# A change to a kernel

A Trainium2 kernel in raw Bass. Each change is traced through the code before it is run; then its result is given, and at the end why.

## The inputs

The reference program's inputs, by name, type and shape:

~~~text
x: float32 [16, 100, 128]
ctx_768: float32 [16, 1444, 96]
L0_attn_wq: float32 [128, 128]
L0_attn_wk: float32 [128, 128]
L0_attn_wv: float32 [128, 128]
L0_xattn_Wq: float32 [128, 1024]
L0_xattn_Wk: float32 [96, 1024]
L0_xattn_Wv: float32 [96, 1024]
L0_xattn_Wo: float32 [1024, 128]
L0_xattn_bo: float32 [128]
L0_ffn_ternary_weight: int32 [128, 128]
L0_ffn_bias: float32 [128]
L0_ffn_act_scale: float32 []
~~~

## The kernel

This version passes the check below. Parts that the changes do not touch are left out, as marked.

~~~python
from contextlib import ExitStack
import concourse.bass as bass
from concourse import mybir
COPIES = [(0, 36, "hi"), (0, 28, "lo"), (0, 36, "hi"), (28, 8, "lo")]
LOW_AT = 64
def decoder_layer(nc, x_in, ctx_in, ctx_last_in, ctxT_in, wself_in, wqT_in, wkT_in, wvT_in, wo_in, bo_in,
                  tern_in, fbias_in, ascale_in, cos_in, sin_in, last_in, out):
    F32, F32R, I32 = mybir.dt.float32, mybir.dt.float32r, mybir.dt.int32
    ALU, ACT, AX = mybir.AluOpType, mybir.ActivationFunctionType, mybir.AxisListType
    B, S, D = x_in.shape
    NK, DC = ctx_in.shape[1:]
    DH, H, _ = wqT_in.shape
    T = B * S
    P = nc.NUM_PARTITIONS
    Q = H * S
    NCH = -(-NK // P)
    FULL = NK // P
    REST = NK - FULL * P
    ROWS = sum(keys for _, keys, _ in COPIES)
    NT = FULL * P + ROWS
    BLK = 4 * S
    PAIR = 2 * BLK
    NP = Q // PAIR
    STEPS = NP * NCH
    LAG = 2
    RING = 3
    QT = -(-Q // P)
    FIRST = -(-PAIR // P)
    PIECES = 3
    PW = 482
    PAT = [0, PW, NK - PW]
    QB = H // 4
    PARTS = 4
    EPS = 1e-5
    MAGIC = 1.5 * 2.0 ** 23
    QMAX = 127.0
    FLT_MAX = 3.4028234663852886e38
    LOOPED = B - 4
    assert STEPS % RING == 0 and STEPS % 2 == 0 and Q % PAIR == 0 and BLK <= 512
    assert sum(keys for _, keys, kind in COPIES if kind == "lo") == REST and ROWS <= P
    assert LOW_AT == sum(keys for _, keys, _ in COPIES[:2]) and COPIES[0][1] == COPIES[2][1] == REST
    with ExitStack() as stack:
        def sb(name, shape, dt=F32):
            return stack.enter_context(nc.sbuf_tensor(name, shape, dt))
        def two(name, shape, dt=F32):
            return [sb(f"{name}{i}", shape, dt) for i in range(2)]
        def sem(name):
            return stack.enter_context(nc.semaphore(name))
        X = sb("X", [S, B, D])
        M = sb("M", [D, H, DC])
        G = sb("G", [DC, H, D])
# ... lines 52 to 70 left out
        cT_lo = two("cT_lo", [DC, NCH * P], F32R)
        cN_hi = two("cN_hi", [P, NCH, DC + 2], F32R)
        cN_lo = two("cN_lo", [P, FULL, DC], F32R)
        last_hi = sb("last_hi", [ROWS, DC], F32R)
        last = sb("last", [P, 2])
        cT_raw = sb("cT_raw", [DC, NT])
        cN_raw = sb("cN_raw", [P, NCH, DC])
        pr_hi = sb("pr_hi", [P, RING, PAIR], F32R)
        pr_lo = sb("pr_lo", [P, RING, PAIR], F32R)
        maxes = sb("maxes", [P, QT, PIECES])
        negmax = sb("negmax", [P, QT])
        negmaxT = sb("negmaxT", [QT, P], F32R)
        sums = sb("sums", [H, S])
        rsums = sb("rsums", [H, S])
        o_sb = sb("o_sb", [DC + 1, Q])
        rrow = sb("rrow", [1, Q])
        rball = sb("rball", [DC, Q])
        st1, st2, st3 = (sb(f"st{i}", [S, 6]) for i in (1, 2, 3))
        mv1, mv2, mv3 = (sb(f"mv{i}", [S, 2]) for i in (1, 2, 3))
        ve1, ve2, ve3 = (sb(f"ve{i}", [S, 1]) for i in (1, 2, 3))
        rs1, rs2, rs3 = (sb(f"rs{i}", [S, 1]) for i in (1, 2, 3))
        xn1 = two("xn1", [S, D])
        xnT = two("xnT", [D, S])
        rt = sb("rt", [D, 2, S])
        rt2 = sb("rt2", [D, 2, S])
        qk = two("qk", [D, 2, S])
        V = two("V", [S, D])
        sc = two("sc", [S, S])
        nsmax = two("nsmax", [S, 1])
        ssum = two("ssum", [S, 1])
        rT = sb("rT", [S, H])
        acc = sb("acc", [S, D])
        rsum = two("rsum", [S, 1])
# ... lines 104 to 113 left out
        banks = stack.enter_context(nc.psum_tensor("banks", [P, 8, 512], F32))
        ST, OUT, MISC = 0, 4, 6
        block = stack.enter_context(nc.Block())
        x_in_s, x_rest_s = sem("x_in_s"), sem("x_rest_s")
        self_in_s = sem("self_in_s")
        last_in_s = sem("last_in_s")
        wqk_in_s, wvo_in_s = sem("wqk_in_s"), sem("wvo_in_s")
        ffn_in_s = sem("ffn_in_s")
        ctx_in_s = sem("ctx_in_s")
        row_a_in_s = sem("row_a_in_s")
        row_in_s = sem("row_in_s")
        sums_in_s = sem("sums_in_s")
        rrow_in_s = sem("rrow_in_s")
        out_s = sem("out_s")
        const_s = sem("const_s")
        mg_ready = sem("mg_ready")
        st_ready = sem("st_ready")
        pv_done = sem("pv_done")
        misc_ready = sem("misc_ready")
        max0_ready = sem("max0_ready")
        m_done, g_done = sem("m_done"), sem("g_done")
        hi_done, exp_done = sem("hi_done"), sem("exp_done")
        o_evac = sem("o_evac")
        qhi_done = sem("qhi_done")
        cThi_done, cNhi_done = sem("cThi_done"), sem("cNhi_done")
        sexp_done = sem("sexp_done")
        vchain = sem("vchain")
        lo_done = sem("lo_done")
        misc_free = sem("misc_free")
        max0_done = sem("max0_done")
        last_done = sem("last_done")
# ... lines 145 to 149 left out
        wffn_done = sem("wffn_done")
        pchain = sem("pchain")
        cTlo_done, cNlo_done, on_done = sem("cTlo_done"), sem("cNlo_done"), sem("on_done")
        rstd_done = [sem(f"rstd{i}_done") for i in (1, 2, 3)]
        x1b_done, x2b_done = sem("x1b_done"), sem("x2b_done")
        def at_least(eng, s, value):
            if not isinstance(value, int) or value > 0:
                eng.wait_ge(s, value)
        SELF = ("T1", "QK", "V", "S", "PT", "AO", "T2")
        START = [("T1", 0), ("T1", 1), ("QK", 0), ("V", 0), ("QK", 1), ("V", 1), ("S", 0), ("S", 1),
                 ("PT", 0), ("PT", 1), ("AO", 0), ("T2", 0)] + [("q", j) for j in range(QB)] + [
                 ("AO", 1), ("T2", 1), ("negmax_a", 0)]
        NSTART = len(START)
        INPUT = {"QK": ("T1",), "V": ("T1",), "AO": ("PT",), "q": ("T2",), "F": ("T3",)}
        GBANKS = [OUT, OUT + 1, MISC, MISC + 1]
        BETWEEN = {0: ("q", 2), 1: ("q", 3), 2: ("AO", 1), 4: ("T2", 1)}
        MAXES = [0, 2, 1, 1, 1, 2, 2, 3, 2, 3, 2, 2, 1, 4, 2, 1, 2, 1, 2, 2, 3]
        MAX_END = len(MAXES)
        AT = {s: [] for s in range(STEPS)}
# ... lines 169 to 179 left out
        LATE = ("q", "y")
# ... lines 181 to 192 left out
        TAIL = [("sums", 1), ("yh", 2), ("yh", 3), ("T3", 0), ("F", 0)]
        def present(b, away, what=None):
            if away == 0:
                return isinstance(b, int) and b == (0 if what in BATCH_0 else B - 1)
            return not isinstance(b, int) or 0 <= b + away < B
        def length(b):
            return sum(present(b, away, what) for items in AT.values() for what, _, away in items)
        FULLBODY = sum(away != 0 for items in AT.values() for _, _, away in items)
        assert FULLBODY % 2 == 0
        def base(b):
            if isinstance(b, int):
                return NSTART + sum(length(i) for i in range(b))
            return NSTART + length(0) - FULLBODY + b * FULLBODY
        def body_uses(b):
            k, found = 0, []
            parity = base(b if isinstance(b, int) else 1)
            for items in AT.values():
                found.append([])
                for what, j, away in items:
                    if present(b, away, what):
                        found[-1].append((what, j, away, base(b) + k, MISC + (parity + k) % 2))
                        k += 1
            return found
        def use_of(b, wanted):
            return next(use for step in body_uses(b) for what, _, _, use, _ in step if what == wanted)
        def batches(eng, body):
            body(0, 0)
            with eng.Fori(0, LOOPED // 2) as i:
                for h in (0, 1):
                    body(i * 2 + (1 + h), 1 - h)
            for b in range(LOOPED + 1, B):
                body(b, b % 2)
        def chunk(s):
            return (s + FULL) % NCH
        def qtile(t):
            return min(t * P, Q - P)
        class Order:
            def __init__(self, eng, s, each):
                self.eng, self.s, self.each = eng, s, each
                self.count = 0
                self.at = 0
                self.looped = False
            def enter(self, b):
                if isinstance(b, int):
                    if b == LOOPED + 1:
                        self.count += LOOPED * self.each
                    else:
                        self.count += self.at
                    self.base = self.count
                else:
                    if not self.looped:
                        self.count += self.at
                        self.looped = True
# ... lines 246 to 249 left out
            def mark(self, ins):
                ins.then_inc(self.s, 1)
                self.at += 1
            def wait(self):
                self.eng.wait_ge(self.s, self.base + self.at)
            def link(self, ins):
                self.mark(ins)
                self.wait()
        @block.sync
        def _(sp):
# ... lines 260 to 265 left out
            def load_ctx(n):
                sp.dma_start(cT_raw[:, :], ctxT_in[n, :, :]).then_inc(ctx_in_s, 16)
                sp.dma_start(cN_raw[:, 0:FULL, :],
                             ctx_in[n, 0:FULL * P, :].rearrange("(p j) d -> p j d", j=FULL)).then_inc(ctx_in_s, 16)
                sp.dma_start(cN_raw[0:ROWS, FULL, :], ctx_last_in[n, :, :]).then_inc(ctx_in_s, 16)
            load_ctx(0)
            for dst, src in ((bo_bc[:, :], bo_in.rearrange("(a d) -> a d", a=1).to_broadcast([S, D])),
                             (fb_bc[:, :], fbias_in.rearrange("(a d) -> a d", a=1).to_broadcast([S, D])),
                             (tern[:, :], tern_in), (scl[:, 0:1], ascale_in.to_broadcast([S, 1]))):
                sp.dma_start(dst, src).then_inc(ffn_in_s, 16)
            for dst, src in ((wvT, wvT_in), (wo, wo_in)):
                sp.dma_start(dst[:, :, :], src).then_inc(wvo_in_s, 16)
            sp.dma_start(X[:, 2:B, :], x_in[2:B, :, :].rearrange("b s d -> s b d")).then_inc(x_rest_s, 16)
            def split_done(n):
                sp.wait_ge(cThi_done, 2 * (n + 1))
                sp.wait_ge(cNhi_done, n + 1)
                sp.wait_ge(cTlo_done, n + 1)
                sp.wait_ge(cNlo_done, n + 1)
                sp.wait_ge(last_done, n + 1)
            def move_negmax(n, par, use, first=0):
                sp.wait_ge(misc_free, use + 1)
                full = Q // P
                sp.dma_start(q_hi[par][DC:DC + 1, first * P:full * P].bitcast(F32),
                             negmaxT[0:full - first, :].bitcast(F32)).then_inc(row_in_s, 16)
                sp.dma_start(q_hi[par][DC:DC + 1, full * P:Q].bitcast(F32),
                             negmaxT[full - first:QT - first, P - (Q - full * P):P].bitcast(F32)).then_inc(row_in_s, 16)
            def move_sums(n):
                sp.wait_ge(o_evac, NP * (n + 1))
                sp.dma_start(sums[:, :], o_sb[DC:DC + 1, :].rearrange("p (h s) -> p h s", h=H)).then_inc(sums_in_s, 16)
                sp.wait_ge(recip_done, n + 1)
                sp.dma_start(rrow[:, :].rearrange("p (h s) -> p h s", h=H), rsums[:, :]).then_inc(rrow_in_s, 16)
            def store(n, par, use):
                sp.wait_ge(misc_free, use + 1)
                sp.dma_start(out[n, :, :], result[par][:, :]).then_inc(out_s, 16)
            split_done(0)
            load_ctx(1)
            sp.wait_ge(misc_free, NSTART)
            sp.dma_start(q_hi[0][DC:DC + 1, 0:FIRST * P].bitcast(F32),
                         negmaxT[0:FIRST, :].bitcast(F32)).then_inc(row_a_in_s, 16)
            def body(b, par):
                ahead = b + 2 if isinstance(b, int) else sp.snap(b + 2)
                before = b - 1 if isinstance(b, int) else sp.snap(b - 1)
                if present(b, 0, "negmax_b"):
                    move_negmax(0, 0, use_of(0, "negmax_b"), FIRST)
                if present(b, -1):
                    move_sums(b - 1)
                if present(b, 2):
                    split_done(b + 1)
                    load_ctx(ahead)
                if present(b, -1):
                    store(before, 1 - par, use_of(b, "F"))
                if present(b, 1):
                    move_negmax(b + 1, 1 - par, use_of(b, "negmax"))
            batches(sp, body)
            store(B - 1, 1, base(B) + TAIL.index(("F", 0)))
            sp.wait_ge(out_s, 16 * B)
        NCONST = 4 + 2 * 6
        @block.gpsimd
        def _(pool):
            nc.gpsimd.memset(ident[:, :], 0.0).then_inc(pchain, 1)
            nc.gpsimd.memset(mask[:, :], 0.0).then_inc(pchain, 1)
            pool.wait_ge(pchain, 2)
            nc.gpsimd.affine_select(out=ident[:, :], in_=ident[:, :], compare_op=ALU.not_equal, fill=1.0,
                                    base=0, pattern=[[-1, P]], channel_multiplier=1).then_inc(const_s, 1)
            nc.gpsimd.affine_select(out=mask[:, :], in_=mask[:, :], compare_op=ALU.is_ge, fill=-FLT_MAX,
                                    base=0, pattern=[[-1, S]], channel_multiplier=1).then_inc(const_s, 1)
            nc.gpsimd.memset(eps[:, :], EPS).then_inc(const_s, 1)
            nc.gpsimd.memset(minus_half[:, :], -0.5).then_inc(const_s, 1)
            made = [4]
            pool.wait_ge(const_s, 4)
            def constant(view, value):
                nc.gpsimd.memset(view.bitcast(F32), value).then_inc(const_s, 1)
                made[0] += 1
                pool.wait_ge(const_s, made[0])
            def padding(i):
                constant(cT_hi[i][:, NT:NCH * P], 0.0)
                constant(cT_lo[i][:, NT:NCH * P], 0.0)
                constant(cN_hi[i][:, FULL, :], 0.0)
                constant(cT_hi[i][DC:DC + 1, 0:NT], 1.0)
                constant(cN_hi[i][:, 0:FULL, DC:DC + 2], 1.0)
                pool.wait_ge(last_in_s, 16)
                nc.gpsimd.tensor_copy(cN_hi[i][:, FULL, DC:DC + 1], last[:, 1:2]).then_inc(const_s, 1)
                made[0] += 1
                pool.wait_ge(const_s, made[0])
            order = Order(pool, pchain, 4)
            order.count = 2
            order.base = 2
            def power(i, n, ve, mv, rs):
                pool.wait_ge(stats_done[i], n + 1)
                order.link(nc.gpsimd.tensor_tensor(out=ve[:, :], in0=mv[:, 1:2], in1=eps[:, :], op=ALU.add))
                nc.gpsimd.tensor_tensor(out=rs[:, :], in0=ve[:, :], in1=minus_half[:, :],
                                        op=ALU.pow).then_inc(rstd_done[i], 1)
            def residual(n, par):
                nc.gpsimd.tensor_tensor(out=X[:, bass.ds(n, 1), :].rearrange("p a d -> p (a d)"), in0=x1[par][:, :], in1=bo_bc[:, :],
                                        op=ALU.add).then_inc(x1b_done, 1)
            def split_T(n, par, rows_in=0):
                pool.wait_ge(cThi_done, 2 * (n + 1))
                at_least(pool, st_ready, (n - 1) * STEPS)
                half = NT // 2
                nc.gpsimd.tensor_tensor(out=cT_lo[par][:, 0:half], in0=cT_raw[:, 0:half],
                                        in1=cT_hi[par][0:DC, 0:half].bitcast(F32), op=ALU.subtract)
                at_least(pool, rrow_in_s, rows_in * 16)
                nc.gpsimd.tensor_tensor(out=cT_lo[par][:, half:NT], in0=cT_raw[:, half:NT],
                                        in1=cT_hi[par][0:DC, half:NT].bitcast(F32), op=ALU.subtract).then_inc(cTlo_done, 1)
            def split_N(n, par):
                pool.wait_ge(cNhi_done, n + 1)
                at_least(pool, pv_done, (n - 1) * STEPS)
                nc.gpsimd.tensor_tensor(out=cN_lo[par][:, :, :], in0=cN_raw[:, 0:FULL, :],
                                        in1=cN_hi[par][:, 0:FULL, 0:DC].bitcast(F32), op=ALU.subtract).then_inc(cNlo_done, 1)
            def normalize(n):
                if isinstance(n, int):
                    pool.wait_ge(rrow_in_s, (n + 1) * 16)
                order.link(nc.gpsimd.partition_broadcast(rball[:, :], rrow[:, :]))
                nc.gpsimd.tensor_tensor(out=o_sb[0:DC, :], in0=o_sb[0:DC, :], in1=rball[:, :],
                                        op=ALU.mult).then_inc(on_done, 1)
            def ffn_input(n):
                power(2, n, ve3, mv3, rs3)
                nc.gpsimd.tensor_tensor(out=x2b[:, :], in0=x2[:, :], in1=fb_bc[:, :], op=ALU.add).then_inc(x2b_done, 1)
            for n in (0, 1):
                power(0, n, ve1, mv1, rs1)
            padding(0)
            pool.wait_ge(ffn_in_s, 16 * 4)
            power(1, 0, ve2, mv2, rs2)
            residual(0, 0)
            split_T(0, 0)
            power(1, 1, ve2, mv2, rs2)
            residual(1, 1)
            split_N(0, 0)
            padding(1)
            def body(b, par):
                order.enter(b)
                if present(b, 2):
                    power(0, b + 2, ve1, mv1, rs1)
                if present(b, 1):
                    split_T(b + 1, 1 - par, b if present(b, -1) else 0)
                if present(b, -1):
                    normalize(b - 1)
                if present(b, 1):
                    split_N(b + 1, 1 - par)
                if present(b, 2):
                    power(1, b + 2, ve2, mv2, rs2)
                    residual(b + 2, par)
                if present(b, -1):
                    ffn_input(b - 1)
            batches(pool, body)
            order.enter(B)
            ffn_input(B - 1)
        @block.scalar
        def _(act):
            def self_exp(n, par):
                act.wait_ge(smax_done, n + 1)
                nc.scalar.activation(sc[par][:, :], sc[par][:, :], ACT.Exp, bias=nsmax[par][:, :],
                                     accum_out=ssum[par][:, :]).then_inc(sexp_done, 1)
            def high_N(n, par, part):
                if part == 0:
                    act.wait_ge(ctx_in_s, (n + 1) * 48)
                    at_least(act, pv_done, (n - 1) * STEPS)
                if part < PARTS - 1:
                    chunks = slice(part * FULL // (PARTS - 1), (part + 1) * FULL // (PARTS - 1))
                    nc.scalar.activation(cN_hi[par][:, chunks, 0:DC], cN_raw[:, chunks, :], ACT.Copy)
                else:
                    nc.scalar.activation(last_hi[:, :], cN_raw[0:ROWS, FULL, :], ACT.Copy).then_inc(cNhi_done, 1)
            def high_q(n, par, j, use, bank):
                act.wait_ge(misc_ready, use + 1)
                nc.scalar.activation(q_hi[par][0:DC, j * BLK:(j + 1) * BLK], banks[0:DC, bank, 0:BLK],
                                     ACT.Copy).then_inc(qhi_done, 1)
            def evacuate(n, pair, y_use=None):
                act.wait_ge(pv_done, n * STEPS + (pair + 1) * NCH)
                if y_use is not None:
                    act.wait_ge(misc_ready, y_use + 1)
                nc.scalar.activation(o_sb[:, pair * PAIR:(pair + 1) * PAIR].rearrange("p (a q) -> p a q", a=2),
                                     banks[0:DC + 1, OUT:OUT + 2, 0:BLK], ACT.Copy).then_inc(o_evac, 1)
            def g_bank(j):
                act.wait_ge(mg_ready, 5 + j)
                nc.scalar.activation(G[:, 4 * j:4 * j + 4, :],
                                     banks[0:DC, GBANKS[j], :].rearrange("p (h d) -> p h d", h=4),
                                     ACT.Copy).then_inc(g_done, 1)
            for j in range(4):
                if 1 <= j <= 2:
                    self_exp(j - 1, j - 1)
                act.wait_ge(mg_ready, j + 1)
                nc.scalar.activation(M[:, 4 * j:4 * j + 4, :],
                                     banks[:, j, 0:4 * DC].rearrange("p (h d) -> p h d", h=4),
                                     ACT.Copy).then_inc(m_done, 1)
            act.wait_ge(const_s, NCONST // 2 + 2)
            for j in range(QB):
                k = START.index(("q", j))
# ... lines 453 to 458 left out
            g_bank(3)
            act.wait_ge(const_s, NCONST)
            def body(b, par):
                at = body_uses(b)
                for s in range(STEPS):
                    n = b * STEPS + s
                    pair = banks[:, ST + 2 * (s % 2):ST + 2 * (s % 2) + 2, 0:BLK]
                    act.wait_ge(st_ready, n + 1)
                    at_least(act, pv_done, n - RING + 1)
                    nc.scalar.activation(pr_hi[:, s % RING, :].rearrange("p (a q) -> p a q", a=2), pair, ACT.Exp,
                                         scale=float(DH) ** -0.5).then_inc(hi_done, 1)
                    nc.scalar.activation(pair, pair, ACT.Exp, scale=float(DH) ** -0.5).then_inc(exp_done, 1)
                    if s == LAG - 1 and present(b, -1):
                        evacuate(b - 1, NP - 1)
                    if s == NCH + LAG - 1:
                        evacuate(b, 0, use_of(b, "y") if present(b, -1) else None)
                    for what, j, away, use, bank in at[s]:
                        if what == "q":
                            high_q(b + 1, 1 - par, j, use, bank)
                    if present(b, 1) and 3 <= s < 3 + PARTS:
                        high_N(b + 1, 1 - par, s - 3)
                    if s == 6 and present(b, 2):
                        self_exp(b + 2, par)
            batches(act, body)
            evacuate(B - 1, NP - 1)
        @block.vector
        def _(dve):
            order = Order(dve, vchain, 10)
            order.base = 0
            link = order.link
            def stats(st, x):
                order.mark(nc.vector.bn_stats(st[:, :], x))
            def aggregate(i, st, mv):
                nc.vector.bn_aggr(mv[:, :], st[:, :]).then_inc(stats_done[i], 1)
            def normalized(i, n, dst, x, mv, rs, done):
                dve.wait_ge(rstd_done[i], n + 1)
                return nc.vector.tensor_scalar(dst, x, mv[:, 0:1], rs[:, :], ALU.subtract, ALU.mult).then_inc(done, 1)
            def row(n):
                return X[:, bass.ds(n, 1), :].rearrange("p a d -> p (a d)")
            def consume(n, par, what, j, use, bank):
                dve.wait_ge(misc_ready, use + 1)
                here = banks[:, bank, :]
                if what == "q":
                    dve.wait_ge(qhi_done, n * QB + j + 1)
                    nc.vector.tensor_tensor(q_lo[par][:, j * BLK:(j + 1) * BLK], here[0:DC, 0:BLK],
                                            q_hi[par][0:DC, j * BLK:(j + 1) * BLK].bitcast(F32),
                                            ALU.subtract).then_inc(misc_free, 1)
                elif what == "max":
# ... lines 507 to 526 left out
                elif what == "negmax":
                    at_least(dve, row_in_s, n * 32)
                    nc.vector.tensor_copy(negmaxT[:, :], here[0:QT, 0:P]).then_inc(misc_free, 1)
                elif what == "T1":
                    nc.vector.tensor_copy(xnT[par][:, :], here[:, 0:S]).then_inc(misc_free, 1)
                elif what == "QK":
                    v = here[:, 0:4 * S].rearrange("p (a m s) -> p a m s", a=2, m=2)
                    at_least(dve, rope_done, n)
                    order.mark(nc.vector.tensor_tensor(rt[:, :, :], v[:, :, 0, :],
                                                       cosT[:, :].unsqueeze(1).to_broadcast([D, 2, S]), ALU.mult))
                    nc.vector.tensor_tensor(rt2[:, :, :], v[:, :, 1, :],
                                            sinT[:, :].unsqueeze(1).to_broadcast([D, 2, S]),
                                            ALU.mult).then_inc(misc_free, 1)
                    dve.wait_ge(misc_free, use + 1)
                    order.wait()
                    nc.vector.tensor_tensor(qk[par][:, :, :], rt[:, :, :], rt2[:, :, :], ALU.add).then_inc(rope_done, 1)
                elif what == "V":
                    nc.vector.tensor_copy(V[par][:, :], here[0:S, 0:D]).then_inc(misc_free, 1)
                elif what == "S":
                    nc.vector.scalar_tensor_tensor(out=sc[par][:, :], in0=here[0:S, 0:S], scalar=float(D) ** -0.5,
                                                   in1=mask[:, :], op0=ALU.mult, op1=ALU.add).then_inc(misc_free, 1)
                    dve.wait_ge(misc_free, use + 1)
                    nc.vector.tensor_reduce(nsmax[par][:, :], sc[par][:, :], AX.X, ALU.max,
# ... lines 550 to 554 left out
                elif what == "AO":
                    order.wait()
                    nc.vector.scalar_tensor_tensor(out=x1[par][:, :], in0=here[0:S, 0:D], scalar=rsum[par][:, :],
                                                   in1=row(n), op0=ALU.mult, op1=ALU.add).then_inc(misc_free, 1)
                    dve.wait_ge(misc_free, use + 1)
                    stats(st2, x1[par][:, :])
                elif what == "T2":
                    nc.vector.tensor_copy(x2T[par][:, :], here[:, 0:S]).then_inc(misc_free, 1)
                elif what == "y":
                    dve.wait_ge(x1b_done, n + 1)
                    nc.vector.tensor_tensor(x2[:, :], here[0:S, 0:D], row(n), ALU.add).then_inc(misc_free, 1)
                    dve.wait_ge(misc_free, use + 1)
                    stats(st3, x2[:, :])
# ... lines 568 to 589 left out
            def quantize(part):
                if part == 0:
                    order.wait()
                    link(nc.vector.tensor_scalar(xneg[:, :], xq[:, :], scl[:, 3:4], 0.0, ALU.mult, ALU.min))
                    link(nc.vector.tensor_scalar(xq[:, :], xq[:, :], scl[:, 3:4], 0.0, ALU.mult, ALU.max))
                elif part == 1:
                    link(nc.vector.scalar_tensor_tensor(out=xq[:, :], in0=xq[:, :], scalar=QMAX, in1=xneg[:, :],
                                                        op0=ALU.min, op1=ALU.add))
                    link(nc.vector.tensor_scalar(xq[:, :], xq[:, :], -QMAX, MAGIC, ALU.max, ALU.add))
                else:
                    nc.vector.tensor_scalar(xq[:, :], xq[:, :], MAGIC, scl[:, 2:3], ALU.subtract,
                                            ALU.mult).then_inc(xd_done, 1)
            def high_T(n, par, half):
                if half == 0:
                    dve.wait_ge(ctx_in_s, (n + 1) * 48)
                    at_least(dve, st_ready, (n - 1) * STEPS)
                keys = slice(half * NT // 2, (half + 1) * NT // 2)
                nc.vector.tensor_copy(cT_hi[par][0:DC, keys], cT_raw[:, keys]).then_inc(cThi_done, 1)
            def last_chunk(n, par):
                dve.wait_ge(cNhi_done, n + 1)
                nc.vector.scalar_tensor_tensor(out=cN_hi[par][0:ROWS, FULL, 0:DC], in0=last_hi[:, :].bitcast(F32),
                                               scalar=last[0:ROWS, 0:1], in1=cN_raw[0:ROWS, FULL, :],
                                               op0=ALU.mult, op1=ALU.add).then_inc(last_done, 1)
            def normalize3(n):
                dve.wait_ge(rstd_done[2], n + 1)
                order.mark(nc.vector.tensor_scalar(xq[:, :], x2[:, :], mv3[:, 0:1], rs3[:, :], ALU.subtract, ALU.mult))
            def start(what, n):
                k = START.index((what, n))
                if what == "q":
                    consume(0, 0, what, n, k, MISC + k % 2)
                else:
                    consume(n, n, what, 0, k, MISC + k % 2)
            dve.wait_ge(x_in_s, 16)
            for n in (0, 1):
# ... lines 624 to 626 left out
                stats(st1, X[:, n, :])
                order.wait()
                aggregate(0, st1, mv1)
                normalized(0, n, xn1[n][:, :], X[:, n, :], mv1, rs1, xn1_done)
# ... lines 631 to 638 left out
            for what, n in START[8:10]:
                start(what, n)
            order.wait()
            start("AO", 0)
            order.wait()
            aggregate(1, st2, mv2)
            normalized(1, 0, xn2[0][:, :], x1[0][:, :], mv2, rs2, xn2_done)
            for use in (("T2", 0), ("q", 0), ("q", 1)):
                start(*use)
            for t in range(FIRST):
# ... lines 649 to 651 left out
                if t in BETWEEN:
                    start(*BETWEEN[t])
                    if BETWEEN[t] == ("AO", 1):
                        order.wait()
                        dve.wait_ge(xn2_done, 1)
                        aggregate(1, st2, mv2)
# ... lines 658 to 662 left out
            nc.vector.tensor_scalar(negmax[:, 0:FIRST], maxes[:, 0:FIRST, 0], -1.0, None,
                                    ALU.mult).then_inc(negmax_a_done, 1)
            start("negmax_a", 0)
            dve.wait_ge(ffn_in_s, 16 * 4)
            nc.vector.tensor_scalar(wffn[:, :], tern[:, :], 1.0, None, ALU.subtract).then_inc(wffn_done, 1)
            link(nc.vector.tensor_scalar(scl[:, 1:2], scl[:, 0:1], 0.0, None, ALU.mult))
            link(nc.vector.tensor_scalar(scl[:, 3:4], scl[:, 0:1], 1e-5, scl[:, 1:2], ALU.max, ALU.add))
# ... lines 670 to 673 left out
            def body(b, par):
                at = body_uses(b)
                order.enter(b)
                for s in range(STEPS):
                    n = b * STEPS + s
                    whats = [what for what, *_ in at[s]]
                    if s == 0 and present(b, 1):
                        high_T(b + 1, 1 - par, 0)
                        high_T(b + 1, 1 - par, 1)
                    if present(b, 2):
                        if s == 0:
                            stats(st1, row(b + 2))
                        if s == 2:
                            normalized(0, b + 2, xn1[par][:, :], row(b + 2), mv1, rs1, xn1_done)
                        if s == 13:
                            normalized(1, b + 2, xn2[par][:, :], x1[par][:, :], mv2, rs2, xn2_done)
                    if present(b, -1):
                        if s == 15:
                            normalize3(b - 1)
                        if 16 <= s <= 18:
                            quantize(s - 16)
                    for what, j, away, use, bank in at[s]:
                        if what not in LATE:
                            consume(b + away, par if away % 2 == 0 else 1 - par, what, j, use, bank)
                    y_before = s > 0 and "y" in [what for what, *_ in at[s - 1]]
                    if s == 0 or "AO" in whats or y_before:
                        order.wait()
                    dve.wait_ge(exp_done, n + 1)
                    dve.wait_ge(hi_done, n + 1)
                    at_least(dve, pv_done, n - RING + 1)
                    if chunk(s) < FULL:
                        low, rows = pr_lo, slice(0, P)
                    else:
                        low, rows = pr_hi, slice(LOW_AT, LOW_AT + REST)
                    slot = ST + 2 * (s % 2)
                    nc.vector.tensor_tensor(low[rows, s % RING, :].rearrange("p (a q) -> p a q", a=2),
                                            banks[rows, slot:slot + 2, 0:BLK],
                                            pr_hi[rows, s % RING, :].bitcast(F32).rearrange("p (a q) -> p a q", a=2),
                                            ALU.subtract).then_inc(lo_done, 1)
                    if s == 10 and present(b, 1):
                        last_chunk(b + 1, 1 - par)
                    if s == 0 and present(b, 2):
                        aggregate(0, st1, mv1)
                    if "AO" in whats:
                        aggregate(1, st2, mv2)
                    if y_before:
                        aggregate(2, st3, mv3)
                    if s == 3 and present(b, -1):
                        dve.wait_ge(sums_in_s, b * 16)
                        nc.vector.reciprocal(rsums[:, :], sums[:, :]).then_inc(recip_done, 1)
                    for what, j, away, use, bank in at[s]:
                        if what in LATE:
                            consume(b + away, par if away % 2 == 0 else 1 - par, what, j, use, bank)
            batches(dve, body)
            order.enter(B)
            for k, (what, j) in enumerate(TAIL):
                if what == "T3":
                    order.wait()
                    aggregate(2, st3, mv3)
                    normalize3(B - 1)
                    for part in range(3):
                        quantize(part)
                consume(B - 1, 1, what, j, base(B) + k, MISC + (base(B) + k) % 2)
        @block.tensor
        def _(pe):
            def fill(n, par, what, j, use, bank, behind):
                if behind in INPUT.get(what, ()):
                    pe.wait_ge(misc_free, use)
                else:
                    at_least(pe, misc_free, use - 1)
                here = banks[:, bank, :]
                if what == "q":
                    for i in range(4):
                        h = 4 * j + i
                        mm = nc.tensor.matmul(here[0:DC, i * S:(i + 1) * S], M[:, h, :], x2T[par][:, :],
                                              start=True, stop=True)
                elif what == "max":
                    t, p = divmod(j, PIECES)
                    if j == 0:
                        pe.wait_ge(cThi_done, 2 * (n + 1))
                    bank_of = [(qtile(i) + P - 1) // BLK for i in range(QT)]
                    if p == 0 and (t == 0 or bank_of[t] > bank_of[t - 1]):
                        pe.wait_ge(qhi_done, n * QB + bank_of[t] + 1)
                    mm = nc.tensor.matmul(here[:, 0:PW], q_hi[par][0:DC, qtile(t):qtile(t) + P],
                                          cT_hi[par][0:DC, PAT[p]:PAT[p] + PW], start=True, stop=True)
                elif what == "max_b":
                    t, p = divmod(j, PIECES)
                    mm = nc.tensor.matmul(here[:, 0:PW], q_hi[par][0:DC, qtile(t):qtile(t) + P],
                                          cT_hi[par][0:DC, PAT[p]:PAT[p] + PW], start=True, stop=True)
                elif what == "negmax_a":
                    pe.wait_ge(negmax_a_done, 1)
                    mm = nc.tensor.transpose(here[0:FIRST, 0:P], negmax[:, 0:FIRST], ident[:, :])
                elif what == "negmax_b":
                    pe.wait_ge(negmax_done, 1)
                    mm = nc.tensor.transpose(here[0:QT - FIRST, 0:P], negmax[:, FIRST:QT], ident[:, :])
                elif what == "negmax":
                    pe.wait_ge(negmax_done, n + 1)
                    mm = nc.tensor.transpose(here[0:QT, 0:P], negmax[:, :], ident[:, :])
                elif what == "T1":
                    pe.wait_ge(xn1_done, n + 1)
                    mm = nc.tensor.transpose(here[:, 0:S], xn1[par][:, :], ident[0:S, 0:S])
                elif what == "QK":
                    for m in range(4):
                        mm = nc.tensor.matmul(here[:, m * S:(m + 1) * S], wself[:, m, :], xnT[par][:, :],
                                              start=True, stop=True)
                elif what == "V":
                    mm = nc.tensor.matmul(here[0:S, 0:D], xnT[par][:, :], wself[:, 4, :], start=True, stop=True)
                elif what == "S":
                    pe.wait_ge(rope_done, n + 1)
                    mm = nc.tensor.matmul(here[0:S, 0:S], qk[par][:, 0, :], qk[par][:, 1, :], start=True, stop=True)
                elif what == "PT":
                    pe.wait_ge(sexp_done, n + 1)
                    mm = nc.tensor.transpose(here[0:S, 0:S], sc[par][:, :], ident[0:S, 0:S])
                elif what == "AO":
                    mm = nc.tensor.matmul(here[0:S, 0:D], prT[par][:, :], V[par][:, :], start=True, stop=True)
                elif what == "T2":
                    pe.wait_ge(xn2_done, n + 1)
                    mm = nc.tensor.transpose(here[:, 0:S], xn2[par][:, :], ident[0:S, 0:S])
                elif what == "y":
                    pe.wait_ge(on_done, n + 1)
                    for h in range(H):
                        mm = nc.tensor.matmul(here[0:S, 0:D], o_sb[0:DC, h * S:(h + 1) * S], G[:, h, :],
                                              start=(h == 0), stop=(h == H - 1))
                elif what == "sums":
                    pe.wait_ge(o_evac, n * NP + j + 1)
                    for i in range(H // NP):
                        q0 = (j * H // NP + i) * S
                        mm = nc.tensor.matmul(here[0:S, i:i + 1], o_sb[DC:DC + 1, q0:q0 + S],
                                              cT_hi[par][DC:DC + 1, 0:1].bitcast(F32), start=True, stop=True)
                elif what == "yh":
                    for i in range(4):
                        h = 4 * j + i
                        mm = nc.tensor.matmul(here[0:S, i * D:(i + 1) * D], o_sb[0:DC, h * S:(h + 1) * S], G[:, h, :],
                                              start=True, stop=True)
                elif what == "T3":
                    pe.wait_ge(xd_done, n + 1)
                    mm = nc.tensor.transpose(here[:, 0:S], xq[:, :], ident[0:S, 0:S])
                elif what == "F":
                    if isinstance(n, int):
                        pe.wait_ge(wffn_done, 1)
                    mm = nc.tensor.matmul(here[0:S, 0:D], xdT[:, :], wffn[:, :], start=True, stop=True)
                mm.then_inc(misc_ready, 1)
            def start(what, n):
                k = START.index((what, n))
                behind = START[k - 1][0] if k else None
                if what == "q":
                    fill(0, 0, what, n, k, MISC + k % 2, behind)
                else:
                    fill(n, n, what, 0, k, MISC + k % 2, behind)
            def m_bank(j):
                for i in range(4):
                    mm = nc.tensor.matmul(banks[:, j, i * DC:(i + 1) * DC], wqT[:, 4 * j + i, :],
                                          wkT[:, 4 * j + i, :], start=True, stop=True)
                mm.then_inc(mg_ready, 1)
            def g_bank(j):
                if j == 0:
                    pe.wait_ge(wvo_in_s, 32)
                if j == 2:
                    pe.wait_ge(misc_free, NSTART - 1)
                for i in range(4):
                    mm = nc.tensor.matmul(banks[0:DC, GBANKS[j], i * D:(i + 1) * D], wvT[:, 4 * j + i, :],
                                          wo[:, 4 * j + i, :], start=True, stop=True)
                mm.then_inc(mg_ready, 1)
# ... lines 837 to 856 left out
            for t in range(FIRST):
                pe.wait_ge(qhi_done, (qtile(t) + P - 1) // BLK + 1)
                at_least(pe, max0_done, t - 1)
                for p in range(PIECES):
# ... lines 861 to 863 left out
                if t == 0:
                    g_bank(1)
                    pe.wait_ge(g_done, 2)
                if t in BETWEEN:
                    start(*BETWEEN[t])
                elif t >= FIRST - 2:
                    g_bank(t - FIRST + 4)
            pe.wait_ge(g_done, 4)
            start("negmax_a", 0)
            pe.wait_ge(max0_done, FIRST)
# ... lines 874 to 926 left out
            def body(b, par):
                at = body_uses(b)
                behind = None
                for s in range(STEPS):
                    slots = 6
                    for i in range(6):
                        if i < 3:
                            scores(b, par, s, i)
                        elif s >= LAG:
                            values(b, par, s - LAG, i - 3)
                        elif present(b, -1):
                            values(b - 1, 1 - par, STEPS + s - LAG, i - 3)
                        for what, j, away, use, bank in at[s][i * len(at[s]) // slots:(i + 1) * len(at[s]) // slots]:
                            fill(b + away, par if away % 2 == 0 else 1 - par, what, j, use, bank, behind)
                            behind = what
# ... lines 942 to 947 left out
def kernel(x, ctx_768, L0_attn_wq, L0_attn_wk, L0_attn_wv, L0_xattn_Wq, L0_xattn_Wk, L0_xattn_Wv,
# ... lines 949 to 952 left out
    B, S, D = x.shape
    NK, DC = ctx_768.shape[1:]
    DH = 64
    H = L0_xattn_Wq.shape[1] // DH
    P = 128
    full = NK // P
    ctx = np.asarray(ctx_768)
    rows = np.concatenate([full * P + first + np.arange(keys) for first, keys, _ in COPIES])
# ... lines 961 to 966 left out
    order = np.concatenate([np.arange(0, D, 2), np.arange(1, D, 2)])
# ... lines 968 to 974 left out
    def by_head(w):
        return np.asarray(w).reshape(w.shape[0], H, DH).transpose(2, 1, 0)
# ... lines 977 to 986 left out
    for name, a in named.items():
        a = np.ascontiguousarray(a)
        arrays["in_" + name] = a
        args.append(nc.dram_tensor("in_" + name, a.shape, mybir.dt.from_np(a.dtype), kind="ExternalInput").ap())
    args.append(nc.dram_tensor("out", (B, S, D), mybir.dt.float32, kind="ExternalOutput").ap())
# ... lines 992 to 995 left out
~~~

## The check

Each version is built for the chip and then run in the instruction-level simulator with its race detector on. The run must end, and the outputs must be finite and agree with the reference within bounds. A version can fail by a data race, a semaphore race, a deadlock, NaN or inf, wrong values, a read of memory that it has not written, or a refusal by the build. The simulator fills memory that was never written with NaN and refuses most reads of bytes that still belong to an earlier tile.

## Change 1, to the kernel above

~~~diff
--- before.py
+++ after.py
@@ -3,6 +3,8 @@
 from concourse import mybir
 COPIES = [(0, 36, "hi"), (0, 28, "lo"), (0, 36, "hi"), (28, 8, "lo")]
 LOW_AT = 64
+STACKED = [(0, 0, 96, 0, 0), (1, 0, 32, 0, 96), (1, 32, 64, 1, 0), (2, 0, 64, 1, 64), (2, 64, 32, 2, 0),
+           (3, 0, 96, 2, 32)]
 def decoder_layer(nc, x_in, ctx_in, ctx_last_in, ctxT_in, wself_in, wqT_in, wkT_in, wvT_in, wo_in, bo_in,
                   tern_in, fbias_in, ascale_in, cos_in, sin_in, last_in, out):
     F32, F32R, I32 = mybir.dt.float32, mybir.dt.float32r, mybir.dt.int32
@@ -30,6 +32,7 @@
     PW = 482
     PAT = [0, PW, NK - PW]
     QB = H // 4
+    KB = 4 * DC // P
     PARTS = 4
     EPS = 1e-5
     MAGIC = 1.5 * 2.0 ** 23
@@ -83,8 +86,10 @@
         sums = sb("sums", [H, S])
         rsums = sb("rsums", [H, S])
         o_sb = sb("o_sb", [DC + 1, Q])
-        rrow = sb("rrow", [1, Q])
-        rball = sb("rball", [DC, Q])
+        rrow = nc.dram_tensor("rrow", [Q], F32).ap()
+        G_st = sb("G_st", [P, KB, 4, D])
+        o_st = sb("o_st", [P, KB, BLK])
+        r_st = sb("r_st", [P, KB, BLK])
         st1, st2, st3 = (sb(f"st{i}", [S, 6]) for i in (1, 2, 3))
         mv1, mv2, mv3 = (sb(f"mv{i}", [S, 2]) for i in (1, 2, 3))
         ve1, ve2, ve3 = (sb(f"ve{i}", [S, 1]) for i in (1, 2, 3))
@@ -126,6 +131,7 @@
         rrow_in_s = sem("rrow_in_s")
         out_s = sem("out_s")
         const_s = sem("const_s")
+        gst_in_s, ost_in_s, rst_in_s = sem("gst_in_s"), sem("ost_in_s"), sem("rst_in_s")
         mg_ready = sem("mg_ready")
         st_ready = sem("st_ready")
         pv_done = sem("pv_done")
@@ -289,11 +295,20 @@
                              negmaxT[0:full - first, :].bitcast(F32)).then_inc(row_in_s, 16)
                 sp.dma_start(q_hi[par][DC:DC + 1, full * P:Q].bitcast(F32),
                              negmaxT[full - first:QT - first, P - (Q - full * P):P].bitcast(F32)).then_inc(row_in_s, 16)
-            def move_sums(n):
+            def move_sums(n, y_use):
                 sp.wait_ge(o_evac, NP * (n + 1))
                 sp.dma_start(sums[:, :], o_sb[DC:DC + 1, :].rearrange("p (h s) -> p h s", h=H)).then_inc(sums_in_s, 16)
+                if y_use is not None:
+                    sp.wait_ge(misc_ready, y_use + 1)
+                for i, row, rows, k, to in STACKED:
+                    sp.dma_start(o_st[to:to + rows, k, :],
+                                 o_sb[row:row + rows, i * BLK:(i + 1) * BLK]).then_inc(ost_in_s, 16)
                 sp.wait_ge(recip_done, n + 1)
-                sp.dma_start(rrow[:, :].rearrange("p (h s) -> p h s", h=H), rsums[:, :]).then_inc(rrow_in_s, 16)
+                sp.dma_start(rrow.rearrange("(h s) -> h s", h=H), rsums[:, :]).then_inc(rrow_in_s, 16)
+                sp.wait_ge(rrow_in_s, (n + 1) * 16)
+                for i, row, rows, k, to in STACKED:
+                    sp.dma_start(r_st[to:to + rows, k, :],
+                                 rrow[i * BLK:(i + 1) * BLK].rearrange("(a q) -> a q", a=1).to_broadcast([rows, BLK])).then_inc(rst_in_s, 16)
             def store(n, par, use):
                 sp.wait_ge(misc_free, use + 1)
                 sp.dma_start(out[n, :, :], result[par][:, :]).then_inc(out_s, 16)
@@ -302,13 +317,16 @@
             sp.wait_ge(misc_free, NSTART)
             sp.dma_start(q_hi[0][DC:DC + 1, 0:FIRST * P].bitcast(F32),
                          negmaxT[0:FIRST, :].bitcast(F32)).then_inc(row_a_in_s, 16)
+            sp.wait_ge(g_done, 4)
+            for i, row, rows, k, to in STACKED:
+                sp.dma_start(G_st[to:to + rows, k, :, :], G[row:row + rows, 4 * i:4 * i + 4, :]).then_inc(gst_in_s, 16)
             def body(b, par):
                 ahead = b + 2 if isinstance(b, int) else sp.snap(b + 2)
                 before = b - 1 if isinstance(b, int) else sp.snap(b - 1)
                 if present(b, 0, "negmax_b"):
                     move_negmax(0, 0, use_of(0, "negmax_b"), FIRST)
                 if present(b, -1):
-                    move_sums(b - 1)
+                    move_sums(b - 1, use_of(b - 1, "y") if present(b, -2) else None)
                 if present(b, 2):
                     split_done(b + 1)
                     load_ctx(ahead)
@@ -347,7 +365,7 @@
                 nc.gpsimd.tensor_copy(cN_hi[i][:, FULL, DC:DC + 1], last[:, 1:2]).then_inc(const_s, 1)
                 made[0] += 1
                 pool.wait_ge(const_s, made[0])
-            order = Order(pool, pchain, 4)
+            order = Order(pool, pchain, 3)
             order.count = 2
             order.base = 2
             def power(i, n, ve, mv, rs):
@@ -373,10 +391,9 @@
                 nc.gpsimd.tensor_tensor(out=cN_lo[par][:, :, :], in0=cN_raw[:, 0:FULL, :],
                                         in1=cN_hi[par][:, 0:FULL, 0:DC].bitcast(F32), op=ALU.subtract).then_inc(cNlo_done, 1)
             def normalize(n):
-                if isinstance(n, int):
-                    pool.wait_ge(rrow_in_s, (n + 1) * 16)
-                order.link(nc.gpsimd.partition_broadcast(rball[:, :], rrow[:, :]))
-                nc.gpsimd.tensor_tensor(out=o_sb[0:DC, :], in0=o_sb[0:DC, :], in1=rball[:, :],
+                pool.wait_ge(ost_in_s, (n + 1) * 16 * len(STACKED))
+                pool.wait_ge(rst_in_s, (n + 1) * 16 * len(STACKED))
+                nc.gpsimd.tensor_tensor(out=o_st[:, :, :], in0=o_st[:, :, :], in1=r_st[:, :, :],
                                         op=ALU.mult).then_inc(on_done, 1)
             def ffn_input(n):
                 power(2, n, ve3, mv3, rs3)
@@ -429,10 +446,10 @@
                 act.wait_ge(misc_ready, use + 1)
                 nc.scalar.activation(q_hi[par][0:DC, j * BLK:(j + 1) * BLK], banks[0:DC, bank, 0:BLK],
                                      ACT.Copy).then_inc(qhi_done, 1)
-            def evacuate(n, pair, y_use=None):
+            def evacuate(n, pair):
                 act.wait_ge(pv_done, n * STEPS + (pair + 1) * NCH)
-                if y_use is not None:
-                    act.wait_ge(misc_ready, y_use + 1)
+                if pair == 0:
+                    at_least(act, ost_in_s, n * 16 * len(STACKED))
                 nc.scalar.activation(o_sb[:, pair * PAIR:(pair + 1) * PAIR].rearrange("p (a q) -> p a q", a=2),
                                      banks[0:DC + 1, OUT:OUT + 2, 0:BLK], ACT.Copy).then_inc(o_evac, 1)
             def g_bank(j):
@@ -471,7 +488,7 @@
                     if s == LAG - 1 and present(b, -1):
                         evacuate(b - 1, NP - 1)
                     if s == NCH + LAG - 1:
-                        evacuate(b, 0, use_of(b, "y") if present(b, -1) else None)
+                        evacuate(b, 0)
                     for what, j, away, use, bank in at[s]:
                         if what == "q":
                             high_q(b + 1, 1 - par, j, use, bank)
@@ -791,9 +808,12 @@
                     mm = nc.tensor.transpose(here[:, 0:S], xn2[par][:, :], ident[0:S, 0:S])
                 elif what == "y":
                     pe.wait_ge(on_done, n + 1)
-                    for h in range(H):
-                        mm = nc.tensor.matmul(here[0:S, 0:D], o_sb[0:DC, h * S:(h + 1) * S], G[:, h, :],
-                                              start=(h == 0), stop=(h == H - 1))
+                    if isinstance(n, int):
+                        pe.wait_ge(gst_in_s, 16 * len(STACKED))
+                    for h in range(4):
+                        for k in range(KB):
+                            mm = nc.tensor.matmul(here[0:S, 0:D], o_st[:, k, h * S:(h + 1) * S], G_st[:, k, h, :],
+                                                  start=(h == 0 and k == 0), stop=(h == 3 and k == KB - 1))
                 elif what == "sums":
                     pe.wait_ge(o_evac, n * NP + j + 1)
                     for i in range(H // NP):
~~~

### Trace

**Step 1. Hunks in order.**
- `STACKED` gives six tuples (group, first row, rows, k, partition). `KB = 4 * DC // P`.
- SBUF `rrow` becomes a DRAM tensor `[Q]`. `rball` goes. `G_st`, `o_st` and `r_st` are added on 128 partitions.
- Semaphores `gst_in_s`, `ost_in_s`, `rst_in_s` are added.
- `move_sums` gains a `misc_ready` wait, six DMAs `o_sb`→`o_st`, a `rrow_in_s` wait and six DMAs `rrow`→`r_st`.
- SP waits `g_done` 4 and issues six DMAs `G`→`G_st` before body 0.
- Pool `Order` goes from 4 to 3. `normalize` multiplies `o_st` by `r_st`, and the broadcast and the `rrow_in_s` wait go.
- `evacuate` loses its y wait and gains an `ost_in_s` wait for pair 0.
- `y` becomes 12 matmuls over `o_st` and `G_st`, with a `gst_in_s` wait under `isinstance(n, int)`.

**Step 2. Shapes.** Four G banks give H=16, and `STACKED` implies DC=96. PW=482 and REST=36 fit NK=1444, FULL=11, NCH=12. `MAXES` sums to 39, so QT=13, which S=100 fits: Q=1600, BLK=400, PAIR=800, NP=2, STEPS=24. KB = 384/128 = 3.

**Step 3. Does the stack cover every partition once?** k=0: 0..96 from group 0, 96..128 from group 1 rows 0..32. k=1: 0..64 from group 1 rows 32..96, 64..128 from group 2 rows 0..64. k=2: 0..32 from group 2 rows 64..96, 32..128 from group 3. All 384 rows appear once, so no NaN row is left. `G_st` takes the same tuples with heads `4*i:4*i+4`, so matmul (h, k) pairs head 4i+h on both sides, and 12 matmuls sum all 16 heads. Start is set only on (0,0) and stop only on (3,2). `r_st` takes `rrow[i*400:(i+1)*400]`, matching the group's columns. Values are right.

**Step 4. Operands and space.** Both matmul operands start at partition 0 with K=128, output [100,128] fp32 in one bank. Pool touches SBUF only. DMAs keep partitions in dim 0. The `to_broadcast` form matches the `bo_bc` load. SBUF changes by 6144+4800+4800−12800 = +2944 bytes per partition. Declarations are partly left out, so the total cannot be formed, and the growth is small.

**Step 5. Pool link count.** A full body calls `power` three times, one link each. The link in `normalize` is gone, so 3 is correct.

**Step 6. May `o_st` be overwritten while y reads it?** In body b, `move_sums(b - 1, use_of(b - 1, "y") ...)` waits for the y of batch b−2, filled in body b−1. The last of its matmuls carries `mm.then_inc(misc_ready, 1)`. At b=1 in the loop `present(b, -2)` is true; the value is NSTART + length(0) − FULLBODY + k + 1, a count from body 0 or earlier. The preceding `o_evac` wait of 2 comes later in the program, so no hang. At b=LOOPED+1 the integer form gives the same numbering. The write is ordered.

**Step 7. `r_st` and DRAM `rrow` reuse.** The y of batch n−1 waited `on_done` n, and Pool waited `rst_in_s` n·96 before that multiply. The SP wait on y therefore also covers the old reads of `rrow` and of `r_st`. The read of `rrow` after its write is closed by `sp.wait_ge(rrow_in_s, (n + 1) * 16)`.

**Step 8. The y wait removed from `evacuate`.** It formerly protected `o_sb` against y, the Pool multiply and the sums DMA. y and the multiply now use `o_st`. Stacked reads are covered by `at_least(act, ost_in_s, n * 16 * len(STACKED))`: at n=b this means batches 0..b−1. What about the sums DMA, whose completion issue order does not give? DVE waits `sums_in_s` b·16 at s=3, before its later `lo_done` and `misc_free` increments. PE fills in later steps wait for those `misc_free` counts before the step that yields `pv_done` b·24+12. `values` is left out, but the printed `misc_free` chain orders it where fills are present. For the last batch `o_sb` is still read by `sums` and `yh`, unchanged.

**Step 9. Deadlock?** ACT at s=13 of body b needs the stacked DMAs. These need `o_evac` 2b, given at s=1, and an old y. `rrow` needs `recip_done` from s=3. Pool's `split_T` needs `rrow_in_s` b·16, sent before SP waits `split_done`. `g_done` 4 is already reached at `misc_free` NSTART, because PE waits it before `negmax_a`. No cycle appears.

**Step 10. Who orders `G_st` before its first read?** The writers are six DMAs, each `.then_inc(gst_in_s, 16)`. The only wait on that semaphore is:

`if isinstance(n, int): pe.wait_ge(gst_in_s, 16 * len(STACKED))`

Trips: in body 0, y (away −1) is absent. Body 1 is built inside `Fori` with b = i*2+1, so n = b−1 is an expression, not an int. The wait is not emitted. For B > 4, y of batches 0..LOOPED−1 runs without it, and the first emitted wait is in body LOOPED+1. `gst_in_s` is a new name, so no unchanged hidden line can wait on it.

**Step 11. Does another chain close it?** The first y waits `on_done` 1, which follows `ost_in_s` 96 and `rst_in_s` 96. Those belong to later DMAs from the same SP queue. The Trainium skill, "DMA: Bandwidth & Descriptors", says completion is not FIFO per issuing engine and that a dependent access has the first DMA's own completion semaphore for its order. The same page says an increment is a strongly ordered write behind earlier writes of its SDMA engine. Row counts 96, 32 and 64 all give k=16, so on silicon the later full counts probably cover `G_st`. That is an argument from engine spread, not a semaphore edge. The analogous `wffn_done` guard differs: `wffn` is written by DVE, whose later `xd_done` reaches PE before F. No engine ever waits for the `G_st` DMAs before body 1.

**Step 12. Weighing.** Values, stack layout, link count and buffer reuse hold. The remaining fault is the PE read of `G_st` in the first looped y, with no wait on `gst_in_s`. In time the DMAs finish long before, so values would be right and no NaN is expected, but a detector that follows semaphores should report an unordered DMA write and PE read. The forecast is a data race on `G_st`; the doubt is whether the detector credits later completions on the same queue.

Verdict before the run: it fails with a data race (chance of passing: 36 in 100).

### Result

The version passed the check. It also gave the right result on a Trainium2 chip.

## Why change 1 passed

A near version failed with a data race:

~~~text
RaceCondition: Serialization hazard (Pool instruction with Q7 core 2 reading SBUF partitions 32-47 then Pool instruction with Q7 core 0 reading SBUF partitions 32-47): the earlier instruction is Pool instruction #52 and engine Pool is only synchronized with Pool instructions through #50 when the current instruction issues; two Q7 cores both reading, or both writing, the same 16 SBUF partitions at the same time can corrupt data and hang the Pool engine (seen on trn2 hardware). Make the Pool engine wait for the earlier instruction's completion before it issues the current one.
Earlier instruction:
[cut]
~~~

From that version to this one (the hunks that bear on the fault; 7 others are left out):

~~~diff
--- before.py
+++ after.py
@@ -4,6 +4,6 @@
 COPIES = [(0, 36, "hi"), (0, 28, "lo"), (0, 36, "hi"), (28, 8, "lo")]
 LOW_AT = 64
-STACKED = [(0, 0, 96, 0, 0), (1, 0, 32, 0, 96), (1, 32, 32, 1, 0), (1, 64, 32, 1, 32), (2, 0, 64, 1, 64),
-           (2, 64, 32, 2, 0), (3, 0, 32, 2, 32), (3, 32, 32, 2, 64), (3, 64, 32, 2, 96)]
+STACKED = [(0, 0, 96, 0, 0), (1, 0, 32, 0, 96), (1, 32, 64, 1, 0), (2, 0, 64, 1, 64), (2, 64, 32, 2, 0),
+           (3, 0, 96, 2, 32)]
 def decoder_layer(nc, x_in, ctx_in, ctx_last_in, ctxT_in, wself_in, wqT_in, wkT_in, wvT_in, wo_in, bo_in,
                   tern_in, fbias_in, ascale_in, cos_in, sin_in, last_in, out):
@@ -87,8 +87,8 @@
         rsums = sb("rsums", [H, S])
         o_sb = sb("o_sb", [DC + 1, Q])
-        rrow = sb("rrow", [1, Q])
-        rball = sb("rball", [DC, Q])
-        G_st = sb("G_st", [P, KB, H // 4, D])
-        o_st = sb("o_st", [P, KB, H // 4, S])
+        rrow = nc.dram_tensor("rrow", [Q], F32).ap()
+        G_st = sb("G_st", [P, KB, 4, D])
+        o_st = sb("o_st", [P, KB, BLK])
+        r_st = sb("r_st", [P, KB, BLK])
         st1, st2, st3 = (sb(f"st{i}", [S, 6]) for i in (1, 2, 3))
         mv1, mv2, mv3 = (sb(f"mv{i}", [S, 2]) for i in (1, 2, 3))
@@ -296,9 +296,18 @@
                 sp.dma_start(q_hi[par][DC:DC + 1, full * P:Q].bitcast(F32),
                              negmaxT[full - first:QT - first, P - (Q - full * P):P].bitcast(F32)).then_inc(row_in_s, 16)
-            def move_sums(n):
+            def move_sums(n, y_use):
                 sp.wait_ge(o_evac, NP * (n + 1))
                 sp.dma_start(sums[:, :], o_sb[DC:DC + 1, :].rearrange("p (h s) -> p h s", h=H)).then_inc(sums_in_s, 16)
+                if y_use is not None:
+                    sp.wait_ge(misc_ready, y_use + 1)
+                for i, row, rows, k, to in STACKED:
+                    sp.dma_start(o_st[to:to + rows, k, :],
+                                 o_sb[row:row + rows, i * BLK:(i + 1) * BLK]).then_inc(ost_in_s, 16)
                 sp.wait_ge(recip_done, n + 1)
-                sp.dma_start(rrow[:, :].rearrange("p (h s) -> p h s", h=H), rsums[:, :]).then_inc(rrow_in_s, 16)
+                sp.dma_start(rrow.rearrange("(h s) -> h s", h=H), rsums[:, :]).then_inc(rrow_in_s, 16)
+                sp.wait_ge(rrow_in_s, (n + 1) * 16)
+                for i, row, rows, k, to in STACKED:
+                    sp.dma_start(r_st[to:to + rows, k, :],
+                                 rrow[i * BLK:(i + 1) * BLK].rearrange("(a q) -> a q", a=1).to_broadcast([rows, BLK])).then_inc(rst_in_s, 16)
             def store(n, par, use):
                 sp.wait_ge(misc_free, use + 1)
@@ -384,14 +392,8 @@
                                         in1=cN_hi[par][:, 0:FULL, 0:DC].bitcast(F32), op=ALU.subtract).then_inc(cNlo_done, 1)
             def normalize(n):
-                if isinstance(n, int):
-                    pool.wait_ge(rrow_in_s, (n + 1) * 16)
-                order.link(nc.gpsimd.partition_broadcast(rball[:, :], rrow[:, :]))
-                for i, row, rows, k, to in STACKED:
-                    piece = nc.gpsimd.tensor_tensor(
-                        out=o_st[to:to + rows, k, :, :],
-                        in0=o_sb[row:row + rows, :].rearrange("p (g i s) -> p i g s", i=4, s=S)[:, i, :, :],
-                        in1=rball[row:row + rows, :].rearrange("p (g i s) -> p i g s", i=4, s=S)[:, i, :, :],
-                        op=ALU.mult)
-                piece.then_inc(on_done, 1)
+                pool.wait_ge(ost_in_s, (n + 1) * 16 * len(STACKED))
+                pool.wait_ge(rst_in_s, (n + 1) * 16 * len(STACKED))
+                nc.gpsimd.tensor_tensor(out=o_st[:, :, :], in0=o_st[:, :, :], in1=r_st[:, :, :],
+                                        op=ALU.mult).then_inc(on_done, 1)
             def ffn_input(n):
                 power(2, n, ve3, mv3, rs3)
~~~

The multiply could most easily have broken while being restacked. The near version did the partition shift on Pool: a loop over `STACKED` with `in0=o_sb[row:row + rows, :]`, no wait between pieces. Its message names core 2, then core 0, reading partitions 32-47. The likely pair is the piece from row 0 with 96 rows, where core 2 has 32-47, and a later piece starting at row 32, where cores are counted from 32. The deciding rule is the message's: two Q7 cores must not read the same 16 partitions without a completion wait between the instructions.

The passing version shifts by DMA (`sp.dma_start(o_st[to:to + rows, k, :], ...)`) and leaves one multiply, `out=o_st[:, :, :], in0=o_st[:, :, :], in1=r_st[:, :, :]`, starting at partition 0. It waits for `ost_in_s` and `rst_in_s` at `(n + 1) * 16 * len(STACKED)`, 96 for batch 0.

The unguarded looped read of `G_st` is covered indirectly. Its six DMAs precede the `o_st` and `r_st` DMAs on SP. Rows of 96, 32 and 64 give k=16, and the DMA skill page says an increment lands only after every earlier write of its SDMA engine. The full 96 on `rst_in_s`, then `on_done`, therefore covers `G_st`. That the detector credits this is likely, but not printed.

The trace in hindsight. Steps 11 and 12 went wrong. Step 11 found the closing facts (k=16 for every row count, strongly ordered increments), then set them aside as "an argument from engine spread, not a semaphore edge". Completion out of FIFO order matters when a later DMA uses fewer engines than the earlier one, which the row counts in `STACKED` exclude. The chain to PE is made of printed waits: `pool.wait_ge(rst_in_s, ...)`, `.then_inc(on_done, 1)`, `pe.wait_ge(on_done, n + 1)`. Step 12 then assumed a detector blind to it. Step 10 is right that the guard is not emitted for an expression n; that missing direct wait is present in the passing version whenever the loop runs.

Step 4 checked only the operands' memory for Pool and did not look at their start partitions, which is the hazard the near version met. The sums in steps 2 and 4 recount correctly.

To carry over. When a DMA's own semaphore is not waited on, check whether a later awaited DMA on the same queue uses every SDMA engine the first used before calling it a race. When Pool work is cut into pieces, compare the start partitions of the operands of all pieces that have no completion wait between them.
